# A change to a kernel

A Trainium2 kernel in raw Bass. Each change is traced through the code before it is run; then its result is given, and at the end why.

## The inputs

From the reference program:

~~~python
kernel_name = 'mk_vit_tower_d2_tok_img1024_r4_66972a'
~~~

The reference program's inputs, by name, type and shape:

~~~text
x: float32 [64, 3, 96, 96]
L0_tok_cls_token: float32 [1, 1, 256]
L0_tok_cls_pos_embedding: float32 [1, 1, 256]
L0_tok_ln1_g: float32 [768]
L0_tok_ln1_b: float32 [768]
L0_tok_W: float32 [768, 256]
L0_tok_bias: float32 [256]
L0_tok_ln2_g: float32 [256]
L0_tok_ln2_b: float32 [256]
L0_attn_wq: float32 [256, 256]
L0_attn_bq: float32 [256]
L0_attn_wk: float32 [256, 256]
L0_attn_bk: float32 [256]
L0_attn_wv: float32 [256, 256]
L0_attn_bv: float32 [256]
L0_attn_wp: float32 [256, 256]
L0_attn_bp: float32 [256]
L0_ffn_w1: float32 [1024, 256]
L0_ffn_conv_w: float32 [1024, 1, 3]
L0_ffn_conv_b: float32 [1024]
L0_ffn_w2: float32 [256, 1024]
L1_attn_Wq: float32 [256, 256]
L1_attn_bq: float32 [256]
L1_attn_Wk: float32 [256, 256]
L1_attn_bk: float32 [256]
L1_attn_Wv: float32 [256, 256]
L1_attn_bv: float32 [256]
L1_attn_Wo: float32 [256, 256]
L1_attn_bo: float32 [256]
L1_attn_rel_bias: float32 [257, 16]
L1_ffn_Wr: float32 [256, 16]
L1_ffn_br: float32 [16]
L1_ffn_W1: float32 [16, 256, 512]
L1_ffn_b1: float32 [16, 512]
L1_ffn_W2: float32 [16, 512, 256]
L1_ffn_b2: float32 [16, 256]
~~~

## The kernel

This version passes the check below. Parts that the changes do not touch are left out, as marked.

~~~python
from contextlib import ExitStack
import numpy as np
import concourse.bass as bass
from concourse import mybir
F32 = mybir.dt.float32
BF16 = mybir.dt.bfloat16
U32 = mybir.dt.uint32
I32 = mybir.dt.int32
ALU = mybir.AluOpType
ACT = mybir.ActivationFunctionType
AX = mybir.AxisListType
P = 128
B, C, IMG, PATCH = 64, 3, 96, 16
HP = IMG // PATCH
NP = HP * HP
T = NP + 1
D = 256
FP = C * PATCH * PATCH
KF = FP // P
H, DH = 16, 16
QH = 64 // DH
FH = 1024
MH = FH // P
E, EH = 16, 512
EPS = 1e-5
MAGIC = 1.5 * 2.0 ** 23
NI = 8
NB = B // NI
CTX = 2
ITERS = NB // CTX
NT = NI * T
J = 3
R = (NT + J - 1) // J
NTP = J * R
NPB = NI * NP
RP = NPB // J
NPAIR = NI // 2
HT = H * T
GH = 3
G = 6
GK = GH * T
PR = 64 + T
Y0 = 2 * PR
DV = DH + 1
COLS = NB * J
PAIRS = 2 * B * T
TILES = (PAIRS + E * (P - 1)) // P
SLOTS = TILES * P
NROWS = SLOTS + P
XW = D + 2
class Bag:
    pass
def phase(nc, fn, *args):
    with ExitStack() as c:
        used = []
        def sem(name):
            used.append(c.enter_context(nc.semaphore(name)))
            return used[-1]
# ... lines 59 to 62 left out
            def _(g):
                start = 0
                for i in range(1, len(numbers) + 1):
                    if i == len(numbers) or numbers[i] != numbers[i - 1] + 1:
                        g.sem_clear(range(numbers[start], numbers[i - 1] + 1))
                        start = i
def group_col(g):
    return GK * g if g < G - 1 else HT - GK
def build(nc, d, out):
    h0 = nc.dram_tensor("tokens_d", (B * T + P, D), F32, kind="Internal").ap()
    base_d = nc.dram_tensor("base_d", (COLS, R, D), F32, kind="Internal").ap()
    xs_d = nc.dram_tensor("xs_d", (NROWS, XW), F32, kind="Internal").ap()
    weighted_d = nc.dram_tensor("weighted_d", (2 * COLS * R + 2 * P, D), F32, kind="Internal").ap()
    b1_d = nc.dram_tensor("b1_d", (3, E * EH), BF16, kind="Internal").ap()
    b2_d = nc.dram_tensor("b2_d", (3, E * D), BF16, kind="Internal").ap()
    with ExitStack() as ctx:
        def sb(name, shape, dt=F32):
            return ctx.enter_context(nc.sbuf_tensor(name, shape, dt))
# ... lines 81 to 86 left out
        k.ps = ctx.enter_context(nc.psum_tensor("ps", [P, 8, 512], F32))
        with ExitStack() as tower_ctx:
            def sbt(name, shape, dt=F32):
                return tower_ctx.enter_context(nc.sbuf_tensor(name, shape, dt))
# ... lines 91 to 113 left out
def setup_embed(nc, ctx, sem, d, k, h0, xs_d, weighted_d, b1_d, b2_d):
    def sb(name, shape, dt=F32):
        return ctx.enter_context(nc.sbuf_tensor(name, shape, dt))
# ... lines 117 to 161 left out
    def start_loads(sp):
        for dst, src in front_loads:
            sp.dma_start(dst, src).then_inc(front_loaded, 16)
# ... lines 165 to 180 left out
    def start_gpsimd(g):
        g.memset(mean_w[:, :], 1.0 / FP).then_inc(ones_set, 1)
        g.memset(k.ones[:, :], 1.0).then_inc(ones_set, 1)
        g.memset(k.half[:, :], -0.5).then_inc(ones_set, 1)
        g.memset(rel_rev[:, :, :], 0.0).then_inc(rel_clear, 1)
        g.memset(zero[:, :], 0.0).then_inc(zero_set, 1)
    def reverse_rel(g):
        g.wait_ge(rel_loaded, 32)
        rr = rel_rev[:, :, :]
        back = bass.AP(rr.tensor, T - 1, [list(rr.ap[0]), [T, H], [-1, T]])
        g.tensor_copy(k.attn[1].bias[:, :].rearrange("p (h t) -> p h t", h=H), back).then_inc(rel_done, 1)
# ... lines 192 to 227 left out
    TCOLS = 2 * FH // ITERS
# ... lines 229 to 267 left out
    NORM = 9
    PIECES = 10
    def pieces(j):
        r, end = RP * j, RP * (j + 1)
        while r < end:
            n = min(end, (r // NP + 1) * NP) - r
            yield r - RP * j, n, r // NP, r % NP
            r += n
    with nc.Block() as block:
        @block.sync
        def _(sp):
            def load(c, it):
                sp.dma_start(c.x[:, :, :], d.x[:, bass.ds(it * (CTX * NPB) + c.s * NPB, NPB)]
                             .rearrange("(k p) n -> p k n", p=P)).then_inc(c.x_loaded, 16)
            start_loads(sp)
            for c in cs:
                load(c, 0)
            for dst, src in mid_loads:
                sp.dma_start(dst, src).then_inc(mid_loaded, 16)
            fill_dram(sp)
            def body(it, last, between=lambda: None):
                for c in cs:
                    if not last:
                        sp.wait_ge(c.prod_mm, it + 1)
                        load(c, it + 1)
                between()
                for c in cs:
                    sp.wait_ge(c.tok_done, it + 1)
                    for j in range(J):
                        for row, n, img, s in pieces(j):
                            sp.dma_start(h0[bass.ds(it * (CTX * NI * T) + ((c.s * NI + img) * T + 1 + s), n), :],
                                         c.tok[row:row + n, j, :]).then_inc(c.stored, 16)
            body(0, False, lambda: store_small(sp))
            with sp.Fori(1, ITERS - 1) as it:
                body(it, False)
            body(ITERS - 1, True)
            for c in cs:
                sp.wait_ge(c.stored, 16 * PIECES * ITERS)
            sp.wait_ge(filled, 16 * 3)
            sp.wait_ge(split_out, 16 * 6)
        @block.scalar
        def _(a):
            def square(c, it):
                a.wait_ge(c.x_loaded, it * 16 + 16)
                for i in range(KF):
                    a.activation(c.xx[:, i, :], c.x[:, i, :], ACT.Square).then_inc(c.squared, 1)
            square(cs[0], 0)
            for dst, src in late_loads:
                a.dma_start(dst, src).then_inc(late_loaded, 16)
            square(cs[1], 0)
            with a.Fori(1, ITERS) as it:
                for c in cs:
                    square(c, it)
            a.wait_ge(late_loaded, 16 * len(late_loads))
            for l in range(2):
                a.mul(k.attn[l].qb[:, :], k.attn[l].qb[:, :], DH ** -0.5).then_inc(q_scaled, 1)
        @block.tensor
        def _(t):
            def products(c, it, first):
                t.wait_ge(c.x_loaded, it * 16 + 16)
                if not first:
                    t.wait_ge(c.z_done, it)
                for j in range(J):
                    for i in range(KF):
                        t.matmul(ps[0:RP, 4 * c.s + j, 0:D + 1], c.x[:, i, RP * j:RP * j + RP], wc[:, i, :],
                                 start=(i == 0), stop=(i == KF - 1))
            def sum_squares(c, it):
                t.wait_ge(c.paired, it + 1)
                for j in range(J):
                    for i in range(KF // 2):
                        mm = t.matmul(ps[0:RP, 4 * c.s + 3, j:j + 1], c.xx[:, i, RP * j:RP * j + RP],
                                      k.ones[:, 0:1], start=(i == 0), stop=(i == KF // 2 - 1))
                mm.then_inc(c.prod_mm, 1)
            start_tensor(t)
            t.wait_ge(centred, 1)
            t.wait_ge(gained, KF + 1)
            products(cs[0], 0, True)
            sum_squares(cs[0], 0)
            products(cs[1], 0, True)
            t.wait_ge(centred, 2)
            t.wait_ge(wsum_done, 2)
            t.matmul(k.ps[:, 7, 0:2], k.ones[:, :], wsum[:, :], start=True, stop=True).then_inc(wsum_mm, 1)
            t.wait_ge(wq_step, 1)
            sum_squares(cs[1], 0)
            with t.Fori(1, ITERS) as it:
                for c in cs:
                    products(c, it, False)
                    sum_squares(c, it)
        @block.gpsimd
        def _(g):
            def pair(c, it, first):
                g.wait_ge(c.squared, it * KF + KF)
                g.tensor_tensor(c.xx[:, 0:KF // 2, :], c.xx[:, 0:KF // 2, :], c.xx[:, KF // 2:KF, :], ALU.add)\
                    .then_inc(c.paired, 1)
            def power(c, it, n):
                g.wait_ge(c.norm, it * NORM + (4, 7)[n])
                g.tensor_tensor(c.rstd[:, :], c.var[:, :], k.half[0:RP, :], ALU.pow).then_inc(c.powers, 1)
            def block_steps(c, it, first, then):
                power(c, it, 0)
                power(c, it, 1)
                then()
                g.wait_ge(c.norm, it * NORM + 9)
                if not first:
                    g.wait_ge(c.stored, it * (16 * PIECES))
                g.tensor_tensor(c.tok[:, :, :], c.z[:, :, :], pos[:, :, :], ALU.add).then_inc(c.tok_done, 1)
            a, b = cs
            start_gpsimd(g)
            pair(a, 0, True)
            g.wait_ge(pos_done, 1)
            block_steps(a, 0, True, lambda: pair(b, 0, True))
            block_steps(b, 0, True, lambda: pair(a, 1, False))
            reverse_rel(g)
            with g.Fori(1, ITERS - 1) as it:
                block_steps(a, it, False, lambda: pair(b, it, False))
                block_steps(b, it, False, lambda: pair(a, it + 1, False))
            last = ITERS - 1
            block_steps(a, last, False, lambda: pair(b, last, False))
            block_steps(b, last, False, lambda: None)
        @block.vector
        def _(v):
            def variance(c, it):
                sums = ps[0:RP, 4 * c.s:4 * c.s + J, D:D + 1].rearrange("p j o -> p (j o)")
                squares = ps[0:RP, 4 * c.s + 3, 0:J]
                v.wait_ge(c.prod_mm, it + 1)
                v.tensor_scalar(c.mean[:, :], sums, 1.0 / FP, None, ALU.mult).then_inc(c.norm, 1)
                v.wait_ge(c.norm, it * NORM + 1)
                v.scalar_tensor_tensor(c.mean[:, :], c.mean[:, :], -1.0, c.mean[:, :], ALU.mult, ALU.mult)\
                    .then_inc(c.norm, 1)
                v.wait_ge(c.norm, it * NORM + 2)
                v.scalar_tensor_tensor(c.var[:, :], squares, 1.0 / FP, c.mean[:, :], ALU.mult, ALU.add)\
                    .then_inc(c.norm, 1)
                v.wait_ge(c.norm, it * NORM + 3)
                v.tensor_scalar(c.var[:, :], c.var[:, :], EPS, None, ALU.add).then_inc(c.norm, 1)
            def project(c, it, first):
                v.wait_ge(c.powers, it * 2 + 1)
                if not first:
                    v.wait_ge(c.tok_done, it)
                for j in range(J):
                    zj = v.scalar_tensor_tensor(c.z[:, j, :], ps[0:RP, 4 * c.s + j, 0:D], c.rstd[:, j:j + 1],
                                                out_bias[:, :], ALU.mult, ALU.add)
                zj.then_inc(c.z_done, 1)
                v.wait_ge(c.z_done, it + 1)
                for j in range(J):
                    st = v.bn_stats(c.st[:, j, :], c.z[:, j, :])
                st.then_inc(c.norm, 1)
                v.wait_ge(c.norm, it * NORM + 5)
                v.nop(nofuse=True)
                for j in range(J):
                    mv = v.bn_aggr(c.mv[:, j, :], c.st[:, j, :])
                mv.then_inc(c.norm, 1)
                v.wait_ge(c.norm, it * NORM + 6)
                v.tensor_scalar(c.var[:, :], c.mv[:, :, 1:2].rearrange("p j o -> p (j o)"), EPS, None, ALU.add)\
                    .then_inc(c.norm, 1)
            def normalise(c, it):
                v.wait_ge(c.powers, it * 2 + 2)
                for j in range(J):
                    zj = v.tensor_scalar(c.z[:, j, :], c.z[:, j, :], c.mv[:, j, 0:1], c.rstd[:, j:j + 1],
                                         ALU.subtract, ALU.mult)
                zj.then_inc(c.norm, 1)
                v.wait_ge(c.norm, it * NORM + 8)
                v.tensor_tensor(c.z[:, :, :], c.z[:, :, :], g2[:, :].unsqueeze(1).broadcast_to([RP, J, D]), ALU.mult)\
                    .then_inc(c.norm, 1)
            start_vector(v)
            for c in cs:
                variance(c, 0)
                project(c, 0, True)
                if c.s == 0:
                    prepare_ternary(v)
                normalise(c, 0)
            small_vector(v)
            ternary(v, 0)
            with v.Fori(1, ITERS) as it:
                for c in cs:
                    variance(c, it)
                    project(c, it, False)
                    normalise(c, it)
                ternary(v, it)
def tower(nc, ctx, sem, k, h0, base_d, xs_d):
    def sb(name, shape, dt=F32):
        return ctx.enter_context(nc.sbuf_tensor("t_" + name, shape, dt))
    SIGNALS = dict(
# ... lines 449 to 464 left out
        c.s, c.sem = s, {n: sem(f"{n}_{s}") for n in SIGNALS}
# ... lines 466 to 486 left out
        def take(n, pattern=None, dt=F32, **dims):
            a = region[:, at[0]:at[0] + n]
            at[0] += n
            if dt != F32:
                a = a.bitcast(dt)
            return a.rearrange(pattern, **dims) if pattern else a
# ... lines 493 to 506 left out
    def wait(eng, c, it, name, n):
        eng.wait_ge(c.sem[name], it * SIGNALS[name] + n)
# ... lines 509 to 511 left out
    LENGTH = dict(project0=30.0, attend0=38.0, ffn=50.0, project1=26.0, attend1=40.0)
    STAGES = tuple(LENGTH)
    def run(eng, stage):
        def stages(c, todo, start=0.0):
            for name, it in todo:
                for point in stage(name, c, it):
                    yield start + LENGTH[name] * point
                start += LENGTH[name]
# ... lines 520 to 537 left out
    PAIR_SPAN = NPAIR + 2.5
    def sync_program(sp):
        def load(c, it):
            row = it * (CTX * NT) + c.s * NT
            sp.dma_start(c.h_in[:, :, :], h0[bass.ds(row, NTP), :].rearrange("(j p) n -> p j n", p=R))\
                .then_inc(c.sem["h_loaded"], 16)
        def store(c, it):
            wait(sp, c, it, "base", 1)
            sp.dma_start(base_d[bass.ds(it * (CTX * J) + c.s * J, J), :, :].rearrange("j p n -> p j n"),
                         c.base[:, :, :]).then_inc(c.sem["base_stored"], 16)
# ... lines 548 to 653 left out
        def add_attention(c, it, l):
            wait(v, c, it, "proj_mm", l + 1)
            wait(v, c, it, "h_bias", l + 1)
            v.tensor_tensor(c.h[:, :, :].rearrange("p j n -> p (j n)"),
                            c.ps[0:R, 2:4, :].rearrange("p b n -> p (b n)")[:, 0:J * D],
                            c.hb[:, :, :].rearrange("p j n -> p (j n)"), ALU.add).then_inc(c.sem["h_attn"], 1)
        def quantise_input(c, it):
            def step(n):
                wait(v, c, it, "quant", n)
# ... lines 663 to 686 left out
        def convolve_left(c, it, m):
            am = c.a[:, m, 0:NT].rearrange(images, i=NI)
            tm = c.t0[:, m, 0:NT].rearrange(images, i=NI)
            wait(v, c, it, "mid", m + 1)
            v.scalar_tensor_tensor(am[:, :, 1:T], tm[:, :, 0:T - 1], k.conv[:, m, 0:1], am[:, :, 1:T],
                                   ALU.mult, ALU.add).then_inc(c.sem["left"], 1)
        def convolve_right(c, it, m):
            am = c.a[:, m, 0:NT].rearrange(images, i=NI)
            tm = c.t0[:, m, 0:NT].rearrange(images, i=NI)
            wait(v, c, it, "left", m + 1)
            v.scalar_tensor_tensor(am[:, :, 0:T - 1], tm[:, :, 1:T], k.conv[:, m, 2:3], am[:, :, 0:T - 1],
                                   ALU.mult, ALU.add).then_inc(c.sem["right"], 1)
        def quantise_hidden(c, it, j):
            src = c.ps[0:R, 2 * (j % 2):2 * (j % 2) + 2, :].rearrange("p b n -> p (b n)")
            def step(n):
                wait(v, c, it, "quant2", 8 * j + n)
# ... lines 703 to 719 left out
        def add_ffn(c, it, j):
            wait(v, c, it, "out_mm", j + 1)
            wait(v, c, it, "quant2", 8 * j + 8)
            v.scalar_tensor_tensor(c.h[:, j, :], c.ps[0:R, 2 * (j % 2) + 1, 0:D], c.unit2[:, j:j + 1], c.h[:, j, :],
                                   ALU.mult, ALU.add).then_inc(c.sem["h_ffn"], 1)
# ... lines 725 to 784 left out
        def power(c, it, n):
            wait(g, c, it, "ln", 4 * n + 3)
            g.tensor_tensor(c.rstd[:, :], c.var[:, :], k.half[0:R, :], ALU.pow).then_inc(c.sem["ln_power"], 1)
        def add_bias(c, it, l):
            wait(g, c, it, "ln", 8 * l + 4)
            h = c.h_in if l == 0 else c.h
            g.tensor_tensor(c.hb[:, :, :], h[:, :, :], k.attn[l].ob[0:R, :].unsqueeze(1).broadcast_to([R, J, D]),
                            ALU.add).then_inc(c.sem["h_bias"], 1)
        def rope_cos(c, it):
            for i in range(4):
                yield 0.3 + 0.04 * i
                wait(g, c, it, "q0", i + 1)
                g.tensor_tensor(c.rc[:, i, :].rearrange(images, i=NI), c.qk[:, i, :].rearrange(images, i=NI),
                                img_bc(k.cos), ALU.mult).then_inc(c.sem["rope_cos"], 1)
        def shift(c, it, q):
            wait(g, c, it, "row_max", q + 1)
            s3 = c.sc2[0:PR, q % 2, :].rearrange("p (h t) -> p h t", h=H)
            g.tensor_tensor(s3, s3, c.mx2[0:PR, q % 2, :].unsqueeze(2).broadcast_to([PR, H, T]), ALU.subtract)\
                .then_inc(c.sem["shifted"], 1)
# ... lines 804 to 832 left out
        def evacuate_x(c, it, n):
            wait(a, c, it, "xt_mm", max(n, 1))
            a.activation(c.xt[:, :, :], c.ps[:, 0:2, 0:NTP], ACT.Copy).then_inc(c.sem["xt"], 1)
# ... lines 836 to 851 left out
        def exponent(c, it, q):
            wait(a, c, it, "shifted", q + 1)
            a.activation(c.sc2[0:PR, q % 2, :], c.sc2[0:PR, q % 2, :], ACT.Exp).then_inc(c.sem["prob"], 1)
        def evacuate_prob(c, it, q):
            wait(a, c, it, "probt_mm", q + 1)
            for b, (g, n) in enumerate(((0, 4), (4, 2))):
                src = c.ps[0:GK, 2 + b, 0:n * PR].rearrange("p (g t) -> p g t", g=n)
                pt = a.activation(c.pt[:, g:g + n, 0:PR], src, ACT.Copy)
            pt.then_inc(c.sem["probt"], 1)
# ... lines 861 to 920 left out
        def project(c, which, l, f, bank):
            w = k.attn[l].w
            for i in range(2):
                mm = t.matmul(c.ps[:, bank, 0:NT], w[:, which, i, P * f:P * f + P], c.xt[:, i, 0:NT],
                              start=(i == 0), stop=(i == 1))
            return mm
        def queries_keys(c, it, l):
            for i in range(4):
                yield 0.2 + 0.04 * i
                if i == 0:
                    wait(t, c, it, "xt", l + 1)
                project(c, i // 2, l, i % 2, i).then_inc(c.sem["qk_mm"], 1)
        def rotate_pairs(c, it):
            for i in range(4):
                yield 0.38 + 0.04 * i
                wait(t, c, it, "q0", i + 1)
                t.matmul(c.ps[:, i, 0:NT], k.rot[:, :], c.qk[:, i, :], start=True, stop=True)\
                    .then_inc(c.sem["rope_mm"], 1)
        def value_products(c, it, l):
            for f in range(2):
                yield 0.56 + 0.05 * f
                wait(t, c, it, *(("rope_sin", f + 1) if l == 0 else ("q1", f + 1)))
                project(c, 2, l, f, f).then_inc(c.sem["v_mm"], 1)
        def value_transposes(c, it, l):
            for q in range(4):
                yield 0.76 + 0.05 * q
                if q < 2:
                    wait(t, c, it, *(("rope_sin", 3 + q) if l == 0 else ("q1", 3 + q)))
                if q == 0:
                    wait(t, c, it, "v_ev", 2 * l + 2)
                for i in range(2):
                    for f in range(2):
                        tr = t.transpose(c.ps[0:GK, (q + 2) % 4, D * i + P * f:D * i + P * f + P],
                                         c.vr[:, f, 2 * q + i, :, :].rearrange("p r t -> p (r t)"), k.ident[:, :])
                tr.then_inc(c.sem["vt_mm"], 1)
        def scores(c, it, q):
            l, p = divmod(q, NPAIR)
            if p == 0:
                wait(t, c, it, *(("rope_sum", 2) if l == 0 else ("q1", 2)))
                wait(t, c, it, "keys", 2 * l + 2)
                wait(t, c, it, "values", 4 * l + 4)
            else:
                wait(t, c, it, "biased", q)
            t.nop(nofuse=True)
            for f in range(2):
                for r in range(2):
                    for i in range(2):
                        rows = slice(64 * r, 64 * r + 64)
                        n = 2 * p + i
                        m = (64, T)[i]
                        mm = t.matmul(c.ps[64 * i:64 * i + m, r, QH * T * f:QH * T * (f + 1)],
                                      c.qt[rows, f, T * n:T * n + m],
                                      c.kd[rows, f, n, :, :].rearrange("p o t -> p (o t)"), start=True, stop=True,
                                      skip_group_check=True)
            mm.then_inc(c.sem["score_mm"], 1)
        def transpose_prob(c, it, q):
            wait(t, c, it, "prob", q + 1)
            if q % NPAIR:
                wait(t, c, it, "yt", q)
            for g in range(G):
                tr = t.transpose(c.ps[0:GK, 2 + g // 4, PR * (g % 4):PR * (g % 4 + 1)],
                                 c.sc2[0:PR, q % 2, group_col(g):group_col(g) + GK], k.ident[0:PR, 0:PR])
            tr.then_inc(c.sem["probt_mm"], 1)
        def weigh_values(c, it, q):
            wait(t, c, it, "probt", q + 1)
            t.nop(nofuse=True)
            for i in range(2):
                for g in range(G):
                    h = GH * g
                    n = min(GH, H - h)
                    m = (64, T)[i]
                    mm = t.matmul(c.ps[64 * i:64 * i + m, 3, Y0 + DV * h:Y0 + DV * (h + n)],
                                  c.pt[:, g, 64 * i:64 * i + m],
                                  c.v[:, 2 * (q % NPAIR) + i, h:h + n, :].rearrange("p h n -> p (h n)"),
                                  start=True, stop=True, skip_group_check=True)
            mm.then_inc(c.sem["pv_mm"], 1)
        def transpose_y(c, it, q):
            wait(t, c, it, "y", q + 1)
            for f in range(2):
                tr = t.transpose(c.ps[:, 2, P * f:P * f + PR], c.y[0:PR, P * f:P * f + P], k.ident[0:PR, 0:PR])
            tr.then_inc(c.sem["yt_mm"], 1)
        def output_projection(c, it, l):
            wait(t, c, it, "yt", NPAIR * (l + 1))
            dst = c.ps[0:R, 2:4, :].rearrange("p b n -> p (b n)")
            for j in range(J):
                for f in range(2):
                    mm = t.matmul(dst[:, D * j:D * j + D], c.yt[:, f, R * j:R * j + R], k.attn[l].w[:, 3, f, :],
                                  start=(f == 0), stop=(f == 1))
            mm.then_inc(c.sem["proj_mm"], 1)
        def transpose_hidden(c, it, j):
            if j == 0:
                wait(t, c, it, "silu", MH)
                wait(t, c, it, "pad", 1)
            if j == 1:
                wait(t, c, it, "hid", MH)
            if j == 2:
                wait(t, c, it, "h_ffn", 1)
            dst = c.ps[0:R, 2 * (j % 2):2 * (j % 2) + 2, :].rearrange("p b n -> p (b n)")
            for m in range(MH):
                tr = t.transpose(dst[:, P * m:P * m + P], c.a[:, m, R * j:R * j + R], k.ident[:, :])
            tr.then_inc(c.sem["hidt_mm"], 1)
        def ffn(c, it):
            yield 0.12
            wait(t, c, it, "quant", 7)
            dst = bft(c.ps[:, 0, :])
            for j in range(J):
                for f in range(2):
                    o = (R + 1) * (J * f + j)
                    tr = t.transpose(dst[:, o:o + R], c.qb[:, j, P * f:P * f + P], k.ident_bf[0:R, 0:R])
            tr.then_inc(c.sem["xq_mm"], 1)
            for j in range(J):
                mm = t.matmul(c.ps[:, 1, R * j:R * j + R], c.unit_in[:, j:j + 1].broadcast_to([R, P]),
                              k.ident[0:R, 0:R], start=True, stop=True)
            mm.then_inc(c.sem["unit_mm"], 1)
            for m in range(MH):
                yield 0.165 + 0.035 * m
                if m == 0:
                    wait(t, c, it, "xq", 1)
                    wait(t, c, it, "h_attn", 1)
                if m == 3:
                    wait(t, c, it, "unit", 1)
                if m >= 4:
                    wait(t, c, it, "hid", m - 3)
                for f in range(2):
                    mm = t.matmul(c.ps[:, (m + 2) % 4, 0:NT], k.w1[:, f, P * m:P * m + P], c.xq[:, f, 0:NT],
                                  start=(f == 0), stop=(f == 1))
                mm.then_inc(c.sem["hid_mm"], 1)
            yield 0.56
            transpose_hidden(c, it, 0)
            yield 0.57
            transpose_hidden(c, it, 1)
            for j in range(J):
                yield (0.66, 0.765, 0.905)[j]
                wait(t, c, it, "quant2", 8 * j + 7)
                dst = bft(c.ps[:, 2 * (j % 2), :])
                for m in range(MH):
                    tr = t.transpose(dst[:, (R + 1) * m:(R + 1) * m + R], c.qb2[0:R, P * m:P * m + P],
                                     k.ident_bf[0:R, 0:R])
                tr.then_inc(c.sem["hq_mm"], 1)
                yield (0.69, 0.79, 0.93)[j]
                wait(t, c, it, "hq", j + 1)
                for m in range(MH):
                    mm = t.matmul(c.ps[0:R, 2 * (j % 2) + 1, 0:D], c.hq[:, m, R * j:R * j + R], k.w2[:, m, :],
                                  start=(m == 0), stop=(m == MH - 1))
                mm.then_inc(c.sem["out_mm"], 1)
                if j == 0:
                    yield 0.764
                    transpose_hidden(c, it, 2)
        def stage(name, c, it):
            if name == "ffn":
                yield from ffn(c, it)
                return
            l = int(name[-1])
            if name.startswith("project"):
                yield 0.12
                transpose_x(c, it, 2 * l)
                yield from queries_keys(c, it, l)
                if l == 0:
                    yield from rotate_pairs(c, it)
                yield from value_products(c, it, l)
                yield from value_transposes(c, it, l)
                return
            for p in range(-2, NPAIR):
                q = NPAIR * l + p
                if p >= 0:
                    yield (p + 1.0) / PAIR_SPAN
                    transpose_prob(c, it, q)
                if p + 2 < NPAIR:
                    yield (0.0, 0.3, p + 1.2)[min(p + 2, 2)] / PAIR_SPAN
                    scores(c, it, q + 2)
                if p >= 0:
                    yield (p + 1.3) / PAIR_SPAN
                    weigh_values(c, it, q)
                    yield (p + 1.6) / PAIR_SPAN
                    transpose_y(c, it, q)
            yield (NPAIR + 0.75) / PAIR_SPAN
            output_projection(c, it, l)
            if l == 1:
                yield (NPAIR + 2.1) / PAIR_SPAN
                transpose_x(c, it, 3)
                yield (NPAIR + 2.3) / PAIR_SPAN
                wait(t, c, it, "xt", 3)
                for j in range(J):
                    for f in range(2):
                        mm = t.matmul(c.ps[0:R, 2, E * j:E * j + E], c.xt[:, f, R * j:R * j + R], k.wr[:, f, :],
                                      start=(f == 0), stop=(f == 1))
                mm.then_inc(c.sem["logit_mm"], 1)
        run(t, stage)
    with nc.Block() as block:
        block.sync(sync_program)
        block.vector(vector_program)
        block.gpsimd(gpsimd_program)
        block.scalar(scalar_program)
        block.tensor(tensor_program)
def experts(nc, ctx, sem, d, k, base_d, xs_d, weighted_d, b1_d, b2_d, out):
    def sb(name, shape, dt=F32):
        return ctx.enter_context(nc.sbuf_tensor(name, shape, dt))
    ew1 = sb("ew1", [P, E, 2, EH])
    ew2 = sb("ew2", [P, E, EH // P, D])
    eb1, eb2 = sb("eb1_rows", [3, E, EH], BF16), sb("eb2_rows", [3, E, D], BF16)
    ones_bf = sb("ones_bf", [P, P], BF16)
    tile_expert = sb("tile_expert", [1, TILES], I32)
    ew_loaded, eb_loaded = sem("ew_loaded"), sem("eb_loaded")
    ps = k.ps
    with ExitStack() as dctx:
        def sbd(name, shape, dt=F32):
            return dctx.enter_context(nc.sbuf_tensor(name, shape, dt))
        w1, w2 = sbd("weight1", [R, COLS]), sbd("weight2", [R, COLS])
        dest = [sbd("dest1", [R, COLS], U32), sbd("dest2", [R, COLS], U32)]
        row_ids = sbd("row_ids", [R, 2, COLS])
        scattered, tagged = [sem("scattered_first_half"), sem("scattered_second_half")], sem("rows_tagged")
        big = [R, COLS, E]
        pr, pr2, ta, tb = (sbd(n, big) for n in ("probs", "probs_rest", "tmp_a", "tmp_b"))
        oh = [sbd("choice1", big), sbd("choice2", big)]
        both = sbd("both", big, BF16)
        red, m1, m2, top = (sbd(n, [R, COLS]) for n in ("red", "m1", "m2", "top"))
        nt, na, nb_ = sbd("n_tiles", [R, E]), sbd("tiles_a", [R, E]), sbd("tiles_b", [R, E])
        tile_cmp, tile_sum = sbd("tile_cmp", [1, TILES, E]), sbd("tile_sum", [1, TILES])
        rank, upto, valid, spare, tile_no = (sbd("rank", [R, E]), sbd("upto", [R, R]), sbd("valid", [R, COLS]),
                                             sbd("spare", [R, 2, COLS]), sbd("tile_no", [1, TILES]))
        upto_bf = sbd("upto_bf", [R, R], BF16)
        t_loaded, step, expo, counted, dests = sem("t_loaded"), sem("step"), sem("expo"), sem("counted"), sem("dests")
        experts_known = sem("experts_known")
        tables = [(rank[:, :], d.rank), (upto[:, :], d.upto), (valid[:, :], d.valid), (spare[:, :, :], d.spare),
                  (tile_no[:, :], d.tile_no), (row_ids[:, :, :], d.row_ids)]
        with nc.Block() as block:
            @block.sync
            def _(sp):
                for dst, src in tables:
                    sp.dma_start(dst, src).then_inc(t_loaded, 16)
                for n, (dst, src) in enumerate(((eb1, b1_d), (eb2, b2_d))):
                    sp.dma_start(dst[:, :, :].rearrange("i e n -> i (e n)"), src).then_inc(eb_loaded, 16)
                for e in range(E):
                    sp.dma_start(ew1[:, e, :, :], d.W1[e].rearrange("(k p) n -> p k n", p=P)).then_inc(ew_loaded, 16)
                for e in range(E):
                    sp.dma_start(ew2[:, e, :, :], d.W2[e].rearrange("(k p) n -> p k n", p=P)).then_inc(ew_loaded, 16)
            @block.scalar
            def _(a):
                a.wait_ge(step, 2)
                a.activation(pr[:, :, :], pr[:, :, :], ACT.Exp).then_inc(expo, 1)
            @block.tensor
            def _(t):
                t.wait_ge(t_loaded, 16 * len(tables))
                t.wait_ge(counted, 1)
                flat = both[:, :, :].rearrange("p c e -> p (c e)")
                t.matmul(ps[0:R, 0, 0:COLS * E], upto_bf[:, :], flat, start=True, stop=True).then_inc(counted, 1)
                t.matmul(ps[0:R, 1, 0:COLS * E], ones_bf[0:R, 0:R], flat, start=True, stop=True).then_inc(counted, 1)
            @block.vector
            def _(v):
                count = [0]
                def beside(instruction):
                    instruction.then_inc(step, 1)
                    count[0] += 1
                def did(instruction):
                    beside(instruction)
                    v.wait_ge(step, count[0])
                def over_e(table):
                    return table[:, :].unsqueeze(2).broadcast_to(big)
                def over_c(table):
                    return table[:, :].unsqueeze(1).broadcast_to(big)
                did(v.tensor_reduce(m1[:, :], k.logits[:, :, :], AX.X, ALU.max))
                did(v.tensor_tensor(pr[:, :, :], k.logits[:, :, :], over_e(m1), ALU.subtract))
                v.wait_ge(t_loaded, 16 * len(tables))
                beside(v.memset(ones_bf[:, :], 1.0))
                beside(v.tensor_copy(upto_bf[:, :], upto[:, :]))
                v.wait_ge(expo, 1)
                did(v.tensor_reduce(red[:, :], pr[:, :, :], AX.X, ALU.add))
                did(v.reciprocal(red[:, :], red[:, :]))
                did(v.tensor_tensor(pr[:, :, :], pr[:, :, :], over_e(red), ALU.mult))
                for n, (src, m) in enumerate(((pr, m1), (pr2, m2))):
                    did(v.tensor_reduce(m[:, :], src[:, :, :], AX.X, ALU.max))
                    did(v.tensor_tensor(ta[:, :, :], src[:, :, :], over_e(m), ALU.is_ge))
                    did(v.tensor_tensor(ta[:, :, :], ta[:, :, :], over_c(rank), ALU.mult))
                    did(v.tensor_reduce(top[:, :], ta[:, :, :], AX.X, ALU.max))
                    did(v.tensor_tensor(oh[n][:, :, :], ta[:, :, :], over_e(top), ALU.is_ge))
                    if n == 0:
                        did(v.scalar_tensor_tensor(pr2[:, :, :].rearrange("p c e -> p (c e)"),
                                                   oh[0][:, :, :].rearrange("p c e -> p (c e)"), -2.0,
                                                   pr[:, :, :].rearrange("p c e -> p (c e)"), ALU.mult, ALU.add))
                beside(v.tensor_tensor(oh[0][:, :, :], oh[0][:, :, :], over_e(valid), ALU.mult))
                did(v.tensor_tensor(oh[1][:, :, :], oh[1][:, :, :], over_e(valid), ALU.mult))
                v.tensor_add(both[:, :, :], oh[0][:, :, :], oh[1][:, :, :]).then_inc(counted, 1)
                did(v.tensor_add(red[:, :], m1[:, :], m2[:, :]))
                did(v.tensor_scalar(red[:, :], red[:, :], 1e-9, None, ALU.max))
                did(v.reciprocal(red[:, :], red[:, :]))
                beside(v.tensor_mul(w1[:, :], m1[:, :], red[:, :]))
                did(v.tensor_mul(w2[:, :], m2[:, :], red[:, :]))
                v.wait_ge(counted, 3)
                did(v.tensor_copy(ta[:, :, :].rearrange("p c e -> p (c e)"), ps[0:R, 1, 0:COLS * E]))
                src, dst = ta, tb
                s = 1
                while s < COLS:
                    beside(v.tensor_copy(dst[:, 0:s, :], src[:, 0:s, :]))
                    did(v.tensor_add(dst[:, s:, :], src[:, s:, :], src[:, 0:COLS - s, :]))
                    src, dst = dst, src
                    s *= 2
                did(v.tensor_scalar(nt[:, :], src[:, COLS - 1, :], 1.0 / P, (P - 1) / P - 0.5 + 0.5 / P,
                                    ALU.mult, ALU.add))
                did(v.tensor_scalar(nt[:, :], nt[:, :], MAGIC, None, ALU.add))
                did(v.tensor_scalar(nt[:, :], nt[:, :], MAGIC, None, ALU.subtract))
                did(v.tensor_copy(na[:, :], nt[:, :]))
                a_, b_ = na, nb_
                s = 1
                while s < E:
                    beside(v.tensor_copy(b_[:, 0:s], a_[:, 0:s]))
                    did(v.tensor_add(b_[:, s:], a_[:, s:], a_[:, 0:E - s]))
                    a_, b_ = b_, a_
                    s *= 2
                did(v.tensor_tensor(b_[:, :], a_[:, :], nt[:, :], ALU.subtract))
                beside(v.tensor_scalar(b_[:, :], b_[:, :], float(P), None, ALU.mult))
                did(v.tensor_tensor(dst[:, :, :].rearrange("p c e -> p (c e)"),
                                    src[:, :, :].rearrange("p c e -> p (c e)"), ps[0:R, 1, 0:COLS * E], ALU.subtract))
                did(v.tensor_tensor(src[:, :, :].rearrange("p c e -> p (c e)"),
                                    dst[:, :, :].rearrange("p c e -> p (c e)"), ps[0:R, 0, 0:COLS * E], ALU.add))
                did(v.tensor_tensor(src[:, :, :], src[:, :, :], over_c(b_), ALU.add))
                for n in range(2):
                    did(v.tensor_tensor(dst[:, :, :], src[:, :, :], oh[n][:, :, :], ALU.mult))
                    did(v.tensor_reduce(red[:, :], dst[:, :, :], AX.X, ALU.add))
                    v.tensor_tensor(dest[n][:, :], red[:, :], spare[:, n, :], ALU.add).then_inc(dests, 1)
                    v.wait_ge(dests, n + 1)
                did(v.tensor_tensor(tile_cmp[:, :, :], tile_no[:, :].unsqueeze(2).broadcast_to([1, TILES, E]),
                                    a_[0:1, :].unsqueeze(1).broadcast_to([1, TILES, E]), ALU.is_ge))
                did(v.tensor_reduce(tile_sum[:, :], tile_cmp[:, :, :], AX.X, ALU.add))
                v.tensor_scalar(tile_expert[:, :], tile_sum[:, :], float(E - 1), None, ALU.min)\
                    .then_inc(experts_known, 1)
            @block.gpsimd
            def _(g):
                g.wait_ge(t_loaded, 16 * len(tables))
                for n, w in enumerate((w1, w2)):
                    g.wait_ge(dests, n + 1)
                    for half in range(2):
                        part = slice(half * COLS // 2, (half + 1) * COLS // 2)
                        if n == 1:
                            g.wait_ge(scattered[half], 16 * COLS // 2)
                        g.tensor_copy(k.xn[:, part, D:D + 1], row_ids[:, n, part].unsqueeze(2)).then_inc(tagged, 1)
                        g.tensor_copy(k.xn[:, part, D + 1:XW], w[:, part].unsqueeze(2)).then_inc(tagged, 1)
                        g.wait_ge(tagged, 4 * n + 2 * half + 2)
                        for i in range(part.start, part.stop):
                            g.indirect_dma_start(xs_d, bass.IndirectOffsetOnAxis(ap=dest[n][:, i:i + 1], axis=0),
                                                 k.xn[:, i, :], None).then_inc(scattered[half], 16)
                for half in range(2):
                    g.wait_ge(scattered[half], 16 * COLS)
    cs = []
    for s in range(2):
        c = Bag()
        c.s = s
        c.x, c.xt = sb(f"mx{s}", [P, XW]), sb(f"mxt{s}", [P, 2, P])
        c.h, c.ht, c.o = sb(f"mh{s}", [P, EH]), sb(f"mht{s}", [P, EH]), sb(f"mo{s}", [P, D])
        c.tag = sb(f"tag{s}", [P, 2])
        c.to, c.weight = sb(f"result_row{s}", [P, 1], U32), sb(f"pair_weight{s}", [P, 1])
        c.x_in, c.x_turned, c.xt_ready = sem(f"x_in{s}"), sem(f"x_turned{s}"), sem(f"xt_ready{s}")
        c.h_mm, c.gelu, c.h_turned, c.ht_ready = sem(f"h_mm{s}"), sem(f"gelu{s}"), sem(f"h_turned{s}"), sem(f"ht_ready{s}")
        c.o_mm, c.o_ready, c.o_out = sem(f"o_mm{s}"), sem(f"o_ready{s}"), sem(f"o_out{s}")
        c.tag_kept, c.tags = sem(f"tag_kept{s}"), sem(f"tags{s}")
        c.ps = ps[:, 4 * s:4 * s + 4, :]
        cs.append(c)
    base_in = sem("base_in")
    N = TILES // 2
    warm = sb("warm", [P, N])
    with nc.Block() as block:
        @block.sync
        def _(sp):
            def load(c, it):
                sp.dma_start(c.x[:, :], xs_d[bass.ds(it * (2 * P) + c.s * P, P), :]).then_inc(c.x_in, 16)
            for c in cs:
                load(c, 0)
            sp.dma_start(k.xn[:, :, 0:D], base_d.rearrange("c r n -> r c n")).then_inc(base_in, 16)
            with sp.Fori(1, N) as it:
                for c in cs:
                    sp.wait_ge(c.x_turned, it)
                    sp.nop(nofuse=True)
                    sp.wait_ge(c.tag_kept, it)
                    sp.nop(nofuse=True)
                    load(c, it)
            sp.wait_ge(base_in, 16)
        @block.gpsimd
        def _(g):
            def body(it, first):
                for c in cs:
                    g.wait_ge(c.tag_kept, it + 1)
                    if not first:
                        g.wait_ge(c.o_out, it * 16)
                    g.nop(nofuse=True)
                    g.tensor_copy(c.to[:, :], c.tag[:, 0:1]).then_inc(c.tags, 1)
                    g.tensor_copy(c.weight[:, :], c.tag[:, 1:2]).then_inc(c.tags, 1)
                for c in cs:
                    g.wait_ge(c.tags, it * 2 + 2)
                    g.wait_ge(c.o_ready, it + 1)
                    g.nop(nofuse=True)
                    g.indirect_dma_start(weighted_d, bass.IndirectOffsetOnAxis(ap=c.to[:, 0:1], axis=0),
                                         c.o[:, :], None).then_inc(c.o_out, 16)
            body(0, True)
            with g.Fori(1, N) as it:
                body(it, False)
            for c in cs:
                g.wait_ge(c.o_out, 16 * N)
        @block.tensor
        def _(t):
            t.wait_ge(ew_loaded, 16 * 2 * E)
            t.wait_ge(eb_loaded, 32)
            def turn_x(c, it):
                t.wait_ge(c.x_in, it * 16 + 16)
                for f in range(2):
                    tr = t.transpose(c.ps[:, 0, P * f:P * f + P], c.x[:, P * f:P * f + P], k.ident[:, :])
                tr.then_inc(c.x_turned, 1)
            def body(it, first, last):
                experts_of = []
                for c in cs:
                    e = t.value_load(tile_expert[0:1, bass.ds(it * 2 + c.s, 1)], min_val=0, max_val=E - 1)
                    experts_of.append(e)
                    t.matmul(c.ps[:, 1, :], ones_bf[0:3, :], eb1[:, bass.ds(e, 1), :].rearrange("i o n -> i (o n)"),
                             start=True, stop=False)
                    t.wait_ge(c.xt_ready, it + 1)
                    for f in range(2):
                        mm = t.matmul(c.ps[:, 1, :], c.xt[:, f, :],
                                      ew1[:, bass.ds(e, 1), f, :].rearrange("p o n -> p (o n)"),
                                      start=False, stop=(f == 1))
                    mm.then_inc(c.h_mm, 1)
                for c in cs:
                    if not last:
                        turn_x(c, it + 1)
                    t.wait_ge(c.gelu, it + 1)
                    for f in range(4):
                        tr = t.transpose(c.ps[:, 2, P * f:P * f + P], c.h[:, P * f:P * f + P], k.ident[:, :])
                    tr.then_inc(c.h_turned, 1)
                for c, e in zip(cs, experts_of):
                    if not first:
                        t.wait_ge(c.o_ready, it)
                    t.matmul(c.ps[:, 3, 0:D], ones_bf[0:3, :], eb2[:, bass.ds(e, 1), :].rearrange("i o n -> i (o n)"),
                             start=True, stop=False)
                    t.wait_ge(c.ht_ready, it + 1)
                    for f in range(4):
                        mm = t.matmul(c.ps[:, 3, 0:D], c.ht[:, P * f:P * f + P],
                                      ew2[:, bass.ds(e, 1), f, :].rearrange("p o n -> p (o n)"),
                                      start=False, stop=(f == 3))
                    mm.then_inc(c.o_mm, 1)
            for c in cs:
                turn_x(c, 0)
            body(0, True, False)
            with t.Fori(1, N - 1) as it:
                body(it, False, False)
            body(N - 1, False, True)
        @block.scalar
        def _(a):
            with a.Fori(0, N) as it:
                a.activation(warm[:, bass.ds(it, 1)], k.ones[:, 0:1], ACT.Gelu)
                for c in cs:
                    a.wait_ge(c.h_mm, it + 1)
                    a.activation(c.h[:, :], c.ps[:, 1, :], ACT.Gelu).then_inc(c.gelu, 1)
        @block.vector
        def _(v):
            def turned_x(c, it, first):
                v.wait_ge(c.x_turned, it + 1)
                if not first:
                    v.wait_ge(c.h_mm, it)
                v.tensor_copy(c.xt[:, :, :].rearrange("p f n -> p (f n)"), c.ps[:, 0, 0:2 * P]).then_inc(c.xt_ready, 1)
                if not first:
                    v.wait_ge(c.tags, it * 2)
                v.tensor_copy(c.tag[:, :], c.x[:, D:XW]).then_inc(c.tag_kept, 1)
            def body(it, first, last):
                for c in cs:
                    v.wait_ge(c.h_turned, it + 1)
                    v.tensor_copy(c.ht[:, :], c.ps[:, 2, :]).then_inc(c.ht_ready, 1)
                    if not last:
                        turned_x(c, it + 1, False)
                for c in cs:
                    v.wait_ge(c.tags, it * 2 + 2)
                    if not first:
                        v.wait_ge(c.o_out, it * 16)
                    v.wait_ge(c.o_mm, it + 1)
                    v.tensor_scalar(c.o[:, :], c.ps[:, 3, 0:D], c.weight[:, :], None, ALU.mult).then_inc(c.o_ready, 1)
            for c in cs:
                turned_x(c, 0, True)
            body(0, True, False)
            with v.Fori(1, N - 1) as it:
                body(it, False, False)
            body(N - 1, False, True)
    taken = ew1[0:R, :, :, :].rearrange("p e f n -> p (e f n)")
    got = [[taken[:, (2 * b + n) * J * D:(2 * b + n + 1) * J * D] for n in range(2)] for b in range(NB)]
    got_in = [sem(f"got_in{b}") for b in range(NB)]
    added, stored = sem("added"), sem("out_stored")
    out_rows = out.rearrange("b t n -> (b t) n")
    last_rows = NT - (J - 1) * R
    with nc.Block() as block:
        def load(eng, b, n):
            rows = (n * COLS + J * b) * R
            eng.dma_start(got[b][n].rearrange("p (j n) -> p j n", j=J),
                          weighted_d[rows:rows + J * R, :].rearrange("(j p) n -> p j n", p=R)).then_inc(got_in[b], 16)
        @block.sync
        def _(sp):
            for b in range(NB):
                load(sp, b, 0)
            sp.wait_ge(stored, 16 * 2 * NB)
        @block.vector
        def _(v):
            for b in range(NB):
                sums = k.xn[:, J * b:J * b + J, 0:D]
                v.wait_ge(got_in[b], 32)
                for n in range(2):
                    v.tensor_tensor(sums, got[b][n].rearrange("p (j n) -> p j n", j=J), sums, ALU.add)\
                        .then_inc(added, 1)
                    if n == 0:
                        v.wait_ge(added, 2 * b + 1)
        @block.scalar
        def _(a):
            for b in range(NB):
                load(a, b, 1)
            for b in range(NB):
                a.wait_ge(added, 2 * b + 2)
                start = NT * b
                a.dma_start(out_rows[start:start + (J - 1) * R, :].rearrange("(j p) n -> p j n", p=R),
                            k.xn[:, J * b:J * b + J - 1, 0:D]).then_inc(stored, 16)
                start += (J - 1) * R
                a.dma_start(out_rows[start:start + last_rows, :], k.xn[0:last_rows, J * b + J - 1, 0:D])\
                    .then_inc(stored, 16)
def shape_constants():
    f = np.float32
    t = {}
    t["ident"] = np.eye(P, dtype=f)
    y, x = np.meshgrid(np.arange(HP), np.arange(HP), indexing="ij")
    omega = (f(1.0) / f(10000.0) ** (np.arange(D // 4, dtype=f) / f(D // 4 - 1))).astype(f)
    ya = (y.reshape(-1)[:, None].astype(f) * omega[None]).astype(f)
    xa = (x.reshape(-1)[:, None].astype(f) * omega[None]).astype(f)
    pe = np.concatenate((np.sin(xa), np.cos(xa), np.sin(ya), np.cos(ya)), axis=1).astype(f)
    t["pos"] = np.ascontiguousarray(pe[np.arange(NPB) % NP].reshape(J, RP, D).transpose(1, 0, 2))
    theta = (f(1.0) / f(10000.0) ** (f(2.0) * np.arange(DH // 2, dtype=f) / f(DH))).astype(f)
    ang = (np.arange(T, dtype=f)[None, :] * theta[(np.arange(P) % DH) // 2][:, None]).astype(f)
    t["cos"], t["sin"] = np.cos(ang).astype(f), np.sin(ang).astype(f)
    rot = np.zeros((P, P), f)
    for i in range(0, P, 2):
        rot[i + 1, i], rot[i, i + 1] = -1.0, 1.0
    t["rot"] = rot
    hm = np.zeros((P, QH), f)
    hm[np.arange(P), (np.arange(P) // DH) % QH] = 1.0
    t["head_mask"] = hm
    vm = np.zeros((GK, H), f)
    for h in range(H):
        r = h % GH if h < GH * (G - 1) else GH - 1
        vm[T * r:T * (r + 1), h] = 1.0
    t["value_mask"] = vm
    causal = np.zeros((P, H, T), f)
    for o in (0, 64):
        q, s = np.arange(T)[:, None], np.arange(T)[None]
        causal[o:o + T] = np.where(s <= q, 0.0, -1e10).astype(f)[:, None, :]
    t["causal"] = causal.reshape(P, HT)
    t["rank"] = np.ascontiguousarray(np.broadcast_to((E - np.arange(E)).astype(f)[None], (R, E)))
    t["upto"] = np.triu(np.ones((R, R), f), 1)
    valid = np.ones((R, COLS), f)
    valid[NT - (J - 1) * R:, J - 1::J] = 0.0
    t["valid"] = valid
    spare = np.zeros((R, 2, COLS), f)
    for n in range(2):
        spare[:, n, :] = (1.0 - valid) * (SLOTS + n * COLS + np.arange(COLS))
    t["spare"] = spare
    t["row_ids"] = ((np.arange(2)[None, :, None] * COLS + np.arange(COLS)[None, None]) * R
                    + np.arange(R)[:, None, None]).astype(f)
    t["filler"] = np.zeros((P, 2, XW), f)
    t["filler"][:, :, D] = 2 * COLS * R + np.arange(2)[None] * P + np.arange(P)[:, None]
    t["tile_no"] = np.arange(TILES, dtype=f)[None]
    return t
def kernel(**inputs):
    import concourse.bacc as bacc
    from concourse.bass_utils import run_bass_kernel_spmd
    a = {n: np.asarray(v) for n, v in inputs.items()}
    nc = bacc.Bacc("TRN2", target_bir_lowering=False, num_devices=1)
    arrays = {}
    def give(name, array):
        array = np.ascontiguousarray(array)
        name = "in_" + name
        arrays[name] = array
        return nc.dram_tensor(name, array.shape, mybir.dt.from_np(array.dtype), kind="ExternalInput").ap()
    def columns(v, n):
        return v.reshape(n, P).T
    d, t = Bag(), shape_constants()
    d.ident, d.pos, d.cos, d.sin, d.rot = (give(n, t[n]) for n in ("ident", "pos", "cos", "sin", "rot"))
    d.head_mask, d.value_mask, d.causal = (give(n, t[n]) for n in ("head_mask", "value_mask", "causal"))
    d.rank, d.upto, d.valid, d.spare, d.tile_no = (give(n, t[n]) for n in ("rank", "upto", "valid", "spare", "tile_no"))
    d.row_ids, d.filler = give("row_ids", t["row_ids"]), give("filler", t["filler"])
    x = a["x"].reshape(B, C, HP, PATCH, HP, PATCH)
    d.x = give("x", x.transpose(3, 5, 1, 0, 2, 4).reshape(FP, B * NP))
    d.cls, d.cls_pos = give("cls", a["L0_tok_cls_token"].reshape(D)), give("cls_pos", a["L0_tok_cls_pos_embedding"].reshape(D))
    d.ln1_g, d.ln1_b = give("ln1_g", columns(a["L0_tok_ln1_g"], KF)), give("ln1_b", columns(a["L0_tok_ln1_b"], KF))
    d.W, d.tok_bias = give("W", a["L0_tok_W"]), give("tok_bias", a["L0_tok_bias"])
    d.ln2_g, d.ln2_b = give("ln2_g", a["L0_tok_ln2_g"]), give("ln2_b", a["L0_tok_ln2_b"])
    d.attn_w = [[give(f"L0_{n}", a[f"L0_attn_{n}"].T) for n in ("wq", "wk", "wv", "wp")],
                [give(f"L1_{n}", a[f"L1_attn_{n}"]) for n in ("Wq", "Wk", "Wv", "Wo")]]
    d.attn_b = [[give(f"L{l}_b{n}", columns(a[f"L{l}_attn_b{n}"], 2)) for n in "qkv"] for l in range(2)]
    d.attn_ob = [give("L0_bp", a["L0_attn_bp"]), give("L1_bo", a["L1_attn_bo"])]
    d.w1T, d.w2T = give("w1T", a["L0_ffn_w1"].T), give("w2T", a["L0_ffn_w2"].T)
    conv = np.concatenate((a["L0_ffn_conv_w"].reshape(FH, 3), a["L0_ffn_conv_b"].reshape(FH, 1)), axis=1)
    d.conv = give("conv", conv.reshape(MH, P, 4).transpose(1, 0, 2))
    d.relT = give("relT", a["L1_attn_rel_bias"].T)
    d.Wr, d.br = give("Wr", a["L1_ffn_Wr"]), give("br", a["L1_ffn_br"])
    d.W1, d.b1, d.W2, d.b2 = (give(n, a[f"L1_ffn_{n}"]) for n in ("W1", "b1", "W2", "b2"))
    out = nc.dram_tensor("out", (B, T, D), F32, kind="ExternalOutput").ap()
    build(nc, d, out)
    r = run_bass_kernel_spmd(nc, [arrays], core_ids=[0])
    return r.results[0]["out"]
~~~

## The check

Each version is built for the chip and then run in the instruction-level simulator with its race detector on. The run must end, and the outputs must be finite and agree with the reference within bounds. A version can fail by a data race, a semaphore race, a deadlock, NaN or inf, wrong values, a read of memory that it has not written, or a refusal by the build. The simulator fills memory that was never written with NaN and refuses most reads of bytes that still belong to an earlier tile.

## Change 1, to the kernel above

~~~diff
--- before.py
+++ after.py
@@ -1153,6 +1153,7 @@
                 for e in range(E):
                     sp.dma_start(ew1[:, e, :, :], d.W1[e].rearrange("(k p) n -> p k n", p=P)).then_inc(ew_loaded, 16)
                 for e in range(E):
+                    sp.wait_ge(ew_loaded, 16 * (E + e - 2))
                     sp.dma_start(ew2[:, e, :, :], d.W2[e].rearrange("(k p) n -> p k n", p=P)).then_inc(ew_loaded, 16)
             @block.scalar
             def _(a):
~~~

### Trace

1. One hunk, in the first block of `experts`, sync program. Inside the second `for e in range(E):` loop it adds `sp.wait_ge(ew_loaded, 16 * (E + e - 2))` ahead of the `ew2` load. No buffer, shape or address changes. The only thing touched is the semaphore `ew_loaded`, with a new waiter on SP.

2. Users of `ew_loaded`. It is created by `sem("ew_loaded")`. It is incremented by 16 in sixteen `ew1` loads and sixteen `ew2` loads, all on SP, for a total of 16 * 32 = 512. The existing wait is `t.wait_ge(ew_loaded, 16 * 2 * E)`, which is 512, in the next block's tensor program. That needs every load, so it is indifferent to completion order.

3. Can the new waits hang? E = 16.
   - e = 0: the threshold is 16 * 14 = 224; 16 loads have been issued, for 256 possible.
   - e = 1: the threshold is 240; 17 loads issued, 272 possible.
   - e = 8: the threshold is 16 * 22 = 352; 24 loads issued, 384 possible.
   - e = 15: the threshold is 16 * 29 = 464; 31 loads issued, 496 possible.

   Every threshold lies 32 below what is already issued, and no load waits on another engine. The tables are issued earlier in the same program, so gpsimd, tensor and vector still get `t_loaded`. No deadlock follows.

4. Memory: does the wait open or close an access? Each `ew2[:, e, :, :]` and `ew1[:, e, :, :]` slice is written once and read only after 512. The later reuse of `ew1` as `taken` lies in a later block. Delaying the `ew2` loads cannot produce a stale read, because the tensor wait still demands the full sum. Data values are unaffected.

5. Is a wait legal here as a semaphore operation? SP may wait; it does so elsewhere, for example in `sp.wait_ge(base_in, 16)`. The operand is a Python integer. Nothing for the build to refuse is visible.

6. Which increments can satisfy the first new wait? At e = 0 sixteen `ew1` loads are issued back to back with no wait between them, so all may be in flight on one semaphore. Reaching 224 of 256 needs fourteen loads' worth of increments. Is it determined which? If loads completed in issue order, it would be loads 0 to 13. The Trainium skill's DMA page says completion is not FIFO per issuing engine: each load spreads over up to 16 SDMA engines that finish independently, each posting its own +1. Thus 224 can be formed from loads 2 to 15, or from partial counts of all sixteen. The same page warns that two DMAs in flight sharing one semaphore let a later one's early completions fill an earlier one's count, and asks for one semaphore per in-flight slot.

7. Do the later waits narrow this? At e = 1 seventeen loads are issued and 240 is asked for, so up to two loads' worth of increments stay outstanding and the remainder can come from any mixture. At e = 8 it is 352 out of 384; at e = 15 it is 464 out of 496. No wait in the loop ever equals the issued total, so each one is ambiguous.

8. Does the rest of the kernel contain a comparable partial wait that would show the ambiguity to be harmless? `got_in[b]` is one semaphore per b and waits for 32, its whole count. `scattered[half]` is split in two, and `g.wait_ge(scattered[half], 16 * COLS // 2)` equals everything issued on that half so far. `c.x_in` in the experts has one load in flight per c, since the next follows `x_turned`. `t_loaded` and `eb_loaded` are waited at their totals. These printed DMA waits are met by exactly one set of increments; the new one is not. Lines left out in `phase` handle clearing and do not alter the order of increments against waits.

9. Does harmless data save it? Nothing SP issues after the wait reads an `ew1` byte, so step 4 stands: no data race and no wrong values. The ambiguity itself is nevertheless the fault the check names as a semaphore race, and it exists from the first new wait on any schedule, since sixteen loads are unordered there.

10. Weighing: no hang, no memory fault and no value change. What remains is the wait at 224 with 256 outstanding, which different loads' increments can meet. The forecast is a semaphore race at the first added wait; the residual chance of a pass is that same-queue loads are treated as ordered.

Verdict before the run: it fails with a semaphore race (chance of passing: 17 in 100).

### Result

The version failed with a semaphore race.

~~~text
SemaphoreRace: SP (I-5505) waits for semaphore $250 ew_loaded >= 224, which can be met by SP (I-5488) (incremented it to 16), SP (I-5489) (incremented it to 32), SP (I-5490) (incremented it to 48), SP (I-5491) (incremented it to 64), SP (I-5492) (incremented it to 80), SP (I-5493) (incremented it to 96), SP (I-5494) (incremented it to 112), SP (I-5495) (incremented it to 128), SP (I-5496) (incremented it to 144), SP (I-5497) (incremented it to 160), SP (I-5498) (incremented it to 176), SP (I-5499) (incremented it to 192), SP (I-5500) (incremented it to 208), SP (I-5501) (incremented it to 224) and also by SP (I-5490) (incremented it to 48), SP (I-5491) (incremented it to 64), SP (I-5492) (incremented it to 80), SP (I-5493) (incremented it to 96), SP (I-5494) (incremented it to 112), SP (I-5495) (incremented it to 128), SP (I-5496) (incremented it to 144), SP (I-5497) (incremented it to 1
~~~

## Trying a fix

Step 6 found this fault, and step 7 extends it to every pass: the message's wait of SP (I-5505) for `ew_loaded >= 224` can be met by I-5488 to I-5501, or by a set that starts at I-5490 and is cut off in print. A repair must make each added wait ask for everything issued before it, `16 * (E + e)`.

~~~diff
--- before.py
+++ after.py
@@ -1154,5 +1154,5 @@
                     sp.dma_start(ew1[:, e, :, :], d.W1[e].rearrange("(k p) n -> p k n", p=P)).then_inc(ew_loaded, 16)
                 for e in range(E):
-                    sp.wait_ge(ew_loaded, 16 * (E + e - 2))
+                    sp.wait_ge(ew_loaded, 16 * (E + e))
                     sp.dma_start(ew2[:, e, :, :], d.W2[e].rearrange("(k p) n -> p k n", p=P)).then_inc(ew_loaded, 16)
             @block.scalar
~~~

At e = 0 the wait asks for 256 from sixteen issued loads, at e = 15 for 496 from thirty-one, so exactly one set of increments meets each, and later increments are ordered after the wait. No wait exceeds what is issued, so no hang follows, and the tensor wait for 512 is untouched. The pacing stays but is stricter, with no load left outstanding. No semaphore or memory is added; only a fault hidden behind the first one remains as a risk. Chance of passing: 94 in 100.

The patched version passed the check.

The pass confirms that waiting for everything issued on `ew_loaded` is accepted; the patched version was not run on a chip. It cures the fault but adds more order than needed: no two `ew2` loads overlap, and the slack of two loads is given up. "A repair must make each added wait ask for everything issued" is too strong, since separate semaphores also serve.

## Why change 1 failed

The rule comes from the message: the increments that meet a wait must not be open to choice. The Trainium skill's DMA page gives the reason: completion is not FIFO per issuing engine, and loads in flight on one semaphore can fill each other's count. Before the change the only wait on `ew_loaded` asked for the full 512, which protected these lines.

On a chip the wait could pass early, but it guards no data: SP reads no weight, and the tensor program waits for 512, the full sum. By the code only the throttling is loose; not run on a chip.

The trace in hindsight. The forecast was right. Step 6 decided it, and steps 2, 3 and 7 hold in their counts: 512 in total, 224 against 256, 240 against 272, 352 against 384, 464 against 496. Step 8's wait on `scattered[half]` does equal all that was issued on that half.

The result settles the doubt in step 10: the increments of these loads on one queue are not taken as ordered for this wait. The patched version agrees, since it changes only the threshold and passes. What step 8 asserts of the unprinted lines of `phase` cannot be checked from the printed code; the verdict did not rest on it.

To carry over. When a wait is added to throttle DMAs that share one semaphore, compare its threshold with the sum already issued on that semaphore: if it is smaller and the loads are unordered, different increments can meet it, even where no data depends on the wait.
